# A change to a kernel

A Trainium2 kernel in raw Bass. Each change is traced through the code before it is run; then its result is given, and at the end why.

## The reference

~~~python
import numpy as np
import jax
import jax.numpy as jnp
def _softmax(x, axis=-1):
    return jax.nn.softmax(x, axis=axis)
def _gelu(x):
    return jax.nn.gelu(x, approximate=True)
def _silu(x):
    return jax.nn.silu(x)
def _sigmoid(x):
    return jax.nn.sigmoid(x)
def _layernorm(x, axis=-1, eps=1e-05):
    m = jnp.mean(x, axis=axis, keepdims=True)
    v = jnp.var(x, axis=axis, keepdims=True)
    return (x - m) / jnp.sqrt(v + eps)
def _scatter_add(tgt, idx, src, axis=0):
    return tgt.at[idx].add(src)
def _segment_sum(src, seg, n):
    return jax.ops.segment_sum(src, seg, n)
kernel_name = 'mk_xattn_ffn_d1_seqx_r4_8e1ab7'
def setup_inputs(seed: int=0):
    np.random.seed(seed)
    _w = jnp.asarray
    def _rec_inputs():
        import jax
        import jax.numpy as jnp
        _rk = jax.random.key(seed)
        x = 4.136e-05 + 0.9999 * jax.random.normal(jax.random.fold_in(_rk, 1), (64, 256, 256), jnp.float32)
        _lenS = 256 - jax.random.randint(jax.random.fold_in(_rk, 7), (64,), 0, max(1, 256 // 4) + 1, jnp.int32)
        _lenS2 = 120 - jax.random.randint(jax.random.fold_in(_rk, 8), (64,), 0, max(1, 120 // 4) + 1, jnp.int32)
        _ctx_1024P = jax.random.normal(jax.random.fold_in(_rk, 11), (64, 16, 256), jnp.float32)
        _ctx_1024c = jax.random.dirichlet(jax.random.fold_in(_rk, 511), 0.3 * jnp.ones((16,), jnp.float32), (64, 120))
        _ctx_1024t = jnp.einsum('bsk,bkd->bsd', _ctx_1024c, _ctx_1024P)
        _ctx_1024t = _ctx_1024t * jax.lax.rsqrt(jnp.mean(jnp.square(_ctx_1024t)) + 1e-12) * 0.953939
        ctx_1024 = 7.22013e-05 + 1.00017 * (_ctx_1024t + 0.3 * jax.random.normal(jax.random.fold_in(_rk, 611), (64, 120, 256), jnp.float32))
        return (x, ctx_1024)
    x, ctx_1024 = _rec_inputs()
    def _L0_xattn_setup():
        import jax, jax.numpy as jnp
        import numpy as np
        D_MODEL = 256
        N_HEADS = 16
        D_HEAD = D_MODEL // N_HEADS
        LN_EPS = 1e-05
        def layer_norm(x, gamma, beta):
            mu = jnp.mean(x, axis=-1, keepdims=True)
            var = jnp.mean(jnp.square(x - mu), axis=-1, keepdims=True)
            return (x - mu) * jax.lax.rsqrt(var + LN_EPS) * gamma + beta
        key = jax.random.key(seed)
        ks = jax.random.split(key, 8)
        B, T = (4, 512)
        s = 1.0 / np.sqrt(D_MODEL)
        return {'encoder_seq': jax.random.normal(ks[0], (B, T, D_MODEL), jnp.float32), 'decoder_seq': jax.random.normal(ks[1], (B, T, D_MODEL), jnp.float32), 'Wq': jax.random.normal(ks[2], (D_MODEL, D_MODEL), jnp.float32) * s, 'bq': jnp.zeros((D_MODEL,), jnp.float32), 'Wk': jax.random.normal(ks[3], (D_MODEL, D_MODEL), jnp.float32) * s, 'bk': jnp.zeros((D_MODEL,), jnp.float32), 'Wv': jax.random.normal(ks[4], (D_MODEL, D_MODEL), jnp.float32) * s, 'bv': jnp.zeros((D_MODEL,), jnp.float32), 'ln_gamma': jnp.ones((D_MODEL,), jnp.float32), 'ln_beta': jnp.zeros((D_MODEL,), jnp.float32)}
    _L0_xattn_all = _L0_xattn_setup()
    _L0_xattn_in = {k: v for k, v in _L0_xattn_all.items() if k in ('Wq', 'bq', 'Wk', 'bk', 'Wv', 'bv', 'ln_gamma', 'ln_beta')}
    del _L0_xattn_all
    def _L0_ffn_setup():
        import jax, jax.numpy as jnp
        import numpy as np
        B, S, H, E = (2, 512, 256, 16)
        key = jax.random.key(seed)
        k0, k1, k2, k3 = jax.random.split(key, 4)
        tokens = jax.random.normal(k0, (B, S, H), dtype=jnp.float32)
        gate_w = jax.random.normal(k1, (E, H), dtype=jnp.float32) * H ** (-0.5)
        expert_w = jax.random.normal(k2, (E, H, H), dtype=jnp.float32) * H ** (-0.5)
        expert_b = jax.random.normal(k3, (E, H), dtype=jnp.float32) * 0.01
        return {'tokens': tokens, 'gate_w': gate_w, 'expert_w': expert_w, 'expert_b': expert_b}
    _L0_ffn_all = _L0_ffn_setup()
    _L0_ffn_in = {k: v for k, v in _L0_ffn_all.items() if k in ('gate_w', 'expert_w', 'expert_b')}
    del _L0_ffn_all
    return {'x': x, 'ctx_1024': ctx_1024, 'L0_xattn_Wq': _L0_xattn_in['Wq'], 'L0_xattn_bq': _L0_xattn_in['bq'], 'L0_xattn_Wk': _L0_xattn_in['Wk'], 'L0_xattn_bk': _L0_xattn_in['bk'], 'L0_xattn_Wv': _L0_xattn_in['Wv'], 'L0_xattn_bv': _L0_xattn_in['bv'], 'L0_xattn_ln_gamma': _L0_xattn_in['ln_gamma'], 'L0_xattn_ln_beta': _L0_xattn_in['ln_beta'], 'L0_ffn_gate_w': _L0_ffn_in['gate_w'], 'L0_ffn_expert_w': _L0_ffn_in['expert_w'], 'L0_ffn_expert_b': _L0_ffn_in['expert_b']}
def reference(x, ctx_1024, L0_xattn_Wq, L0_xattn_bq, L0_xattn_Wk, L0_xattn_bk, L0_xattn_Wv, L0_xattn_bv, L0_xattn_ln_gamma, L0_xattn_ln_beta, L0_ffn_gate_w, L0_ffn_expert_w, L0_ffn_expert_b):
    import jax
    import jax.numpy as jnp
    def _L0_xattn_ref(encoder_seq, decoder_seq, Wq, bq, Wk, bk, Wv, bv, ln_gamma, ln_beta):
        import jax, jax.numpy as jnp
        import numpy as np
        D_MODEL = 256
        N_HEADS = 16
        D_HEAD = D_MODEL // N_HEADS
        LN_EPS = 1e-05
        def layer_norm(x, gamma, beta):
            mu = jnp.mean(x, axis=-1, keepdims=True)
            var = jnp.mean(jnp.square(x - mu), axis=-1, keepdims=True)
            return (x - mu) * jax.lax.rsqrt(var + LN_EPS) * gamma + beta
        B, T_dec, _ = decoder_seq.shape
        T_enc = encoder_seq.shape[1]
        q = (decoder_seq @ Wq.T + bq).reshape(B, T_dec, N_HEADS, D_HEAD)
        k = (encoder_seq @ Wk.T + bk).reshape(B, T_enc, N_HEADS, D_HEAD)
        v = (encoder_seq @ Wv.T + bv).reshape(B, T_enc, N_HEADS, D_HEAD)
        scale = 1.0 / np.sqrt(D_HEAD)
        kv = jnp.einsum('bthd,bthe->bhde', k, v)
        att = jnp.einsum('bqhd,bhde->bqhe', q, kv) * scale
        att = att.reshape(B, T_dec, D_MODEL)
        return layer_norm(att + decoder_seq, ln_gamma, ln_beta)
    def _L0_ffn_ref(tokens, gate_w, expert_w, expert_b):
        import jax, jax.numpy as jnp
        import numpy as np
        B, S, H, E = (2, 512, 256, 16)
        b, s, h = tokens.shape
        logits = jnp.einsum('bsh,eh->bse', tokens, gate_w)
        weights = jax.nn.softmax(logits, axis=-1)
        top2_w, top2_idx = jax.lax.top_k(weights, 2)
        flat = tokens.reshape(b * s, h)
        flat_w = top2_w.reshape(b * s, 2)
        flat_idx = top2_idx.reshape(b * s, 2)
        y = jax.nn.relu(jnp.einsum('nh,edh->ned', flat, expert_w) + expert_b[None, :, :])
        sel = jnp.take_along_axis(y, flat_idx[:, :, None], axis=1)
        out = jnp.sum(sel * flat_w[:, :, None], axis=1)
        return out.reshape(b, s, h)
    x = x + _L0_xattn_ref(ctx_1024, _layernorm(x, axis=-1), L0_xattn_Wq, L0_xattn_bq, L0_xattn_Wk, L0_xattn_bk, L0_xattn_Wv, L0_xattn_bv, L0_xattn_ln_gamma, L0_xattn_ln_beta)
    x = x + _L0_ffn_ref(_layernorm(x, axis=-1), L0_ffn_gate_w, L0_ffn_expert_w, L0_ffn_expert_b)
    return x
_drawn_inputs = setup_inputs
def setup_inputs(seed=0):
    import zlib
    import numpy as np
    out = dict(_drawn_inputs(seed))
    spreads = {'L0_xattn_bq': (0.0, 0.1),
     'L0_xattn_bk': (0.0, 0.1),
     'L0_xattn_bv': (0.0, 0.1),
     'L0_xattn_ln_gamma': (1.0, 0.2),
     'L0_xattn_ln_beta': (0.0, 0.1)}
    factors = {'L0_ffn_expert_b': 38.448}
    for name, (base, spread) in spreads.items():
        noise = np.random.default_rng([zlib.crc32(name.encode()), seed]).standard_normal(out[name].shape)
        drawn = base * np.exp(spread * noise) if base else spread * noise
        out[name] = jnp.asarray(drawn.astype(out[name].dtype))
    for name, factor in factors.items():
        out[name] = (out[name] * factor).astype(out[name].dtype)
    return out
~~~

## The kernel

This version passes the check below. Parts that the changes do not touch are left out, as marked.

~~~python
from contextlib import ExitStack
import concourse.bass as bass
from concourse import mybir
F32 = mybir.dt.float32
F32R = mybir.dt.float32r
BF16 = mybir.dt.bfloat16
I32 = mybir.dt.int32
U32 = mybir.dt.uint32
ALU = mybir.AluOpType
ACT = mybir.ActivationFunctionType
AX_X = mybir.AxisListType.X
P = 128
NB, S, D = 64, 256, 256
SC = 120
NH = 16
E = 16
NT = S // P
KC = D // P
TOK = NB * S
SCALE = (D // NH) ** -0.5
EPS = 1e-5
W0_COL, W1_COL, S_COL, ID_COL, POS_COL, RANK_COL, E0_COL, E1_COL = range(D, D + 8)
ROW = D + 8
FULL = D + ROW
BINS = E // 2
REGION = TOK + P
MIDDLES = BINS * REGION
TILES = TOK // P + BINS
SPARE = (BINS + 1) * REGION
ROWS = SPARE + BINS * P
PAD_ID = TOK
OUT_ROWS = TOK + TILES * P
DUMP = TILES * P
BUMP = DUMP + 2 * E * P
LEAD, FILLS = 12, 34
V = 24
PAIRS = V // 2
FILL = TILES // FILLS
WHOLE_PAIRS = TOK // P // 2
TRIPS = (WHOLE_PAIRS + BINS) // PAIRS
MIXED = PAIRS - BINS
WARM_START, WARM_ATTEND, WARM_H2, WARM_GATE, WARM_TABLE, WARM_LOADS, WARM_BOUNDARY, WARM_ROWS = 12, 7, 4, 6, 21, 18, 18, 4
WARM_AFTER = 8
WE_PIECES = 8
ROW_CHUNKS = E * D // P
SLABS = 8
GROUP, GROUPS = 2, E // 2
SUM_STEP = SLABS + 2
FIRST_FOLD, FOLD_STEPS = SUM_STEP + 2, 3
FIRST_HEAD = FIRST_FOLD + FOLD_STEPS
SPLIT_PAIRS, PART_LAG = 8, 2
RB = 4
LOG_EXP_SET = 6
class Batch:
    def __init__(self, c):
        self.c = c
    def __sub__(self, n):
        return Batch(self.c - n)
    def __add__(self, n):
        return Batch(self.c + n)
    def exists(self):
        return 0 <= self.c < NB
    def times(self, k, plus=0):
        return k * self.c + plus
    def uses(self, bufs, k):
        return k * (self.c // bufs + 1)
    def buf(self, bufs):
        return self.c % bufs
def settle(eng, passed):
    eng.sem_inc(passed, 1)
def dense_steps(step, low, high):
    for s in range(low, high):
        step(Batch(s))
def expert_bodies(eng, body, k, peel_first=0, peel_last=0):
    for i in range(peel_first):
        body(k, i)
    with eng.Fori(peel_first, TRIPS - peel_last) as i:
        body(k, i)
    for i in range(TRIPS - peel_last, TRIPS):
        body(k, i)
def pair_number(k, i, j):
    return i * PAIRS + (k * TRIPS * PAIRS + j)
def mixed_pair(i, j):
    return isinstance(i, int) and i == TRIPS - 1 and MIXED <= j < PAIRS
def rows_loaded(k, i, j):
    n = j % PAIRS
    each_pass = 32 * TRIPS - 16 * (n >= MIXED)
    return i * 32 + (32 * (j // PAIRS) + 32 - 16 * mixed_pair(i, j) + k * each_pass - 16 * (k + 1) * (n == 0))
def put_count(k, i, j):
    n = j % PAIRS
    each_pass = 32 * TRIPS - 16 * (n >= MIXED - 1)
    return i * 32 + (32 * (j // PAIRS) + k * each_pass)
def first_trip(i):
    return isinstance(i, int) and i == 0
def table_reader(nc, eng, table, column, max_val):
    regs = [eng.alloc_register(f"column{column}_{n}") for n in range(V)]
    def read(k, i):
        count = min(P - i * V, V) if isinstance(i, int) else V
        row = column * 2 + k
        eng.load(regs[0:count], table[row:row + 1, bass.ds(i * V, count)])
        return [nc.snap(r, min_val=0, max_val=max_val[k]) for r in regs[0:count]]
    return read
def build(nc, x, ctx_t, wkv_t, wq_t, gate_t, we_t, we_slabs, bkv, be, bq, gamma, beta, out):
    bins = [nc.dram_tensor("bins0", [ROWS, ROW], F32, kind="Internal").ap(),
            nc.dram_tensor("bins1", [BUMP + TILES * P, FULL], F32, kind="Internal").ap()]
    be_dram = nc.dram_tensor("be_dram", [E * D], F32, kind="Internal").ap()
    with ExitStack() as ctx:
        def sb(name, shape, dt=F32):
            return ctx.enter_context(nc.sbuf_tensor(name, shape, dt))
        def ps(name, shape, dt=F32):
            return ctx.enter_context(nc.psum_tensor(name, shape, dt))
        def sem(name):
            return ctx.enter_context(nc.semaphore(name))
# ... lines 114 to 117 left out
        before = sb("before", [P, P], BF16)
# ... lines 119 to 141 left out
        zeros = sb("zeros", [P, 2 * D])
# ... lines 143 to 200 left out
        row_in = sb("row_in", [P, V, FULL])
        row_flat = row_in[:].rearrange("p v r -> p (v r)")
        wkv = row_flat[:, 0:4 * D].rearrange("p (c n) -> p c n", c=KC)
        slab_sum = row_flat[:, 4 * D:8 * D].rearrange("p (m j) -> p m j", m=ROW_CHUNKS)
        we_minus = row_flat[:, 8 * D:8 * D + KC * GROUP * D].rearrange("p (c n) -> p c n", c=KC)
# ... lines 206 to 253 left out
        s_prefill = sem("second_bins_filled")
# ... lines 255 to 291 left out
        s_oh = sem("onehot_ready")
        s_exp = sem("exps_ready")
        s_w0 = sem("first_weight_ready")
        s_w1 = sem("second_weight_ready")
        s_id = sem("ids_advanced")
        s_prk = sem("ranks_ready")
        s_pick = sem("rank_picked")
        s_pos = sem("positions_ready")
        s_end = sem("rank_ends_ready")
        s_tab = sem("table_step")
        s_found = sem("table_columns_ready")
        s_tt = sem("table_transposed")
        s_new = sem("new_rows_of_tiles_ready")
        s_spread = sem("new_rows_spread")
        s_bump = sem("repeated_rows_marked")
        s_table = sem("table_placed")
        s_in = [sem(f"row_pair_loaded{n}") for n in range(PAIRS)]
        s_in0 = sem("first_row_tile_loaded")
        s_prt0 = sem("first_row_tile_transposed")
        s_rhead0 = sem("first_row_tile_head_ready")
        s_rt0 = sem("first_row_tile_copied")
        s_py0 = sem("first_tile_multiplied")
        s_y0 = sem("first_tile_result_ready")
        s_loc0 = sem("first_second_position_step")
        s_sum0 = sem("first_tile_rows_summed")
        s_mixed = sem("mixed_tiles_found")
        s_weights = sem("mixed_weights_ready")
        s_mixed_loc = sem("mixed_second_position_step")
        s_half = sem("mixed_half_summed")
        s_prt = sem("row_pair_transposed")
        s_rhead = sem("row_heads_ready")
        s_rt = sem("row_pair_copied")
        s_py = sem("pair_multiplied")
        s_y = sem("pair_result_ready")
        s_loc = sem("second_position_step")
        s_part = [sem(f"partial_sums_loaded{n}") for n in range(SPLIT_PAIRS)]
        s_sum2 = sem("pair_rows_summed")
        s_put = [sem(f"pair_rows_put{n}") for n in range(PAIRS)]
        x_v = x.rearrange("(n p t) d -> n p t d", p=P, t=NT)
        def batch_of(view, b):
            return view[b.c]
        def pieces(step, each):
            return range(max(0, min(step * each, WE_PIECES)), max(0, min((step + 1) * each, WE_PIECES)))
        def piece(n):
            return slice(n * E * D // WE_PIECES, (n + 1) * E * D // WE_PIECES)
        def expert(e):
            return slice(e * D, (e + 1) * D)
        def group(g):
            return slice(g * GROUP * D, (g + 1) * GROUP * D)
        block = ctx.enter_context(nc.Block())
        @block.sync
        def _(sp):
            def load(b):
                n = b.buf(4)
                if b.c >= 4:
                    sp.wait_ge(s_xb, (b - 4).times(1, 1))
                    sp.wait_ge(s_h, (b - 4).times(1, 1))
                    sp.wait_ge(s_crest, (b - 4).times(1, 1))
                sp.dma_start(x_sb[:, n], batch_of(x_v, b)).then_inc(s_x[n], 16)
                sp.dma_start(c_sb[:, n], batch_of(ctx_t, b)).then_inc(s_c[n], 16)
            load(Batch(0))
            wkv_of = wkv_t.rearrange("(c p) n -> p c n", p=P)
            for c in range(KC):
                sp.dma_start(wkv[:, c, :], wkv_of[:, c, :]).then_inc(s_wkv[c], 16)
            sp.dma_start(wq[:], wq_t.rearrange("(c p) n -> p c n", p=P)).then_inc(s_wq, 16)
            load(Batch(1))
            sp.dma_start(bq_sb[:], bq).then_inc(s_wq, 16)
            sp.dma_start(kv_bias[:], bkv.partition_broadcast(SC)).then_inc(s_bkv, 16)
            sp.dma_start(beta_sb[:], beta.partition_broadcast(P)).then_inc(s_beta, 16)
            sp.dma_start(gamma_sb[:], gamma.partition_broadcast(P)).then_inc(s_gamma, 16)
            sp.dma_start(wg[:], gate_t.rearrange("(c p) n -> p c n", p=P)).then_inc(s_wg, 16)
            sp.dma_start(be_in[:], be.rearrange("(p n) -> p n", p=P)).then_inc(s_be_in, 16)
            load(Batch(2))
            load(Batch(3))
            sp.dma_start(slab_sum.rearrange("p m j -> p (m j)"), we_slabs[0]).then_inc(s_slab0, 16)
            def prepare_experts(step):
                if step == SUM_STEP + 1:
                    sp.wait_ge(s_less, 2)
                    sp.dma_start(be_dram.rearrange("(p m) -> p m", p=P), be_less[:, 1]).then_inc(s_ebd, 16)
                for n in pieces(step - 4, 1):
                    sp.dma_start(we[:, :, piece(n)],
                                 we_t.rearrange("(c p) n -> p c n", p=P)[:, :, piece(n)]
                                 ).then_inc(s_we[n // (WE_PIECES // 2)], 16)
                if step in (LEAD - 4, LEAD - 3):
                    q = step - (LEAD - 4)
                    spare = bins[0][SPARE + 4 * q * P:SPARE + 4 * (q + 1) * P, :].rearrange("(j p) d -> p j d", p=P)
                    sp.dma_start(spare[:, :, 0:D], zeros[:, 0:D].unsqueeze(1).to_broadcast([P, 4, D])
                                 ).then_inc(s_init, 16)
                    sp.dma_start(spare[:, :, D:ROW], pad_facts[:, 1, 4 * q:4 * q + 4, :]).then_inc(s_init, 16)
                if step == 0:
                    sp.wait_ge(s_const, 2)
                    ends = bins[0][REGION:REGION + MIDDLES, :].rearrange("(r n) d -> n r d", n=REGION)[0:P]
                    sp.dma_start(ends[:, :, 0:D], zeros[:, 0:D].unsqueeze(1).to_broadcast([P, BINS, D])
                                 ).then_inc(s_init, 16)
# ... lines 386 to 393 stand in the diff
                nxt = s + 4
                if nxt.exists():
                    load(nxt)
                if s.c < LEAD:
                    prepare_experts(s.c)
                if LEAD <= s.c < LEAD + FILLS:
                    fill_second(s.c - LEAD)
            dense_steps(step, 0, NB)
# ... lines 402 to 408 stand in the diff
            def mixed_rows(k):
                sp.wait_ge(s_mixed, 1)
                sp.load(mixed_regs, mixed_at[0:1, k, :])
                return [nc.snap(r, min_val=0, max_val=(ROWS - P, DUMP - P)[k]) for r in mixed_regs]
            def rows_of(k, i):
                firsts = first_rows(k, i)
                if isinstance(i, int) and i == TRIPS - 1:
                    firsts = firsts + [f for m in mixed_rows(k) for f in (m, None)]
                return firsts
            def load_first(k, i):
                firsts = rows_of(k, i)
                for j in range(1 if first_trip(i) else 0, PAIRS):
                    if not first_trip(i):
                        sp.wait_ge(s_put[j], put_count(k, i, j))
                    for t in range(1 if mixed_pair(i, j) else 2):
                        sp.dma_start(row_in[:, 2 * j + t, D:FULL], bins[k][bass.ds(firsts[2 * j + t], P), :]
                                     ).then_inc(s_in[j], 16)
            def load_second(k, i):
                firsts = rows_of(k, i)
                def load_part(j, low, high, landed):
                    for t in range(2 * j, 2 * j + (1 if mixed_pair(i, j) else 2)):
                        first = first_trip(i) and t == 0 and landed is s_in[0]
                        sp.dma_start(row_in[:, t, low:high], bins[k][bass.ds(firsts[t], P), low:high]
                                     ).then_inc(s_in0 if first else landed, 16)
                if first_trip(i):
                    for j in range(PAIRS):
                        sp.wait_ge(s_put[j], put_count(1, 0, j))
                    for j in range(SPLIT_PAIRS + PART_LAG):
                        if j < SPLIT_PAIRS:
                            load_part(j, D, FULL, s_in[j])
                        if j >= PART_LAG:
                            load_part(j - PART_LAG, 0, D, s_part[j - PART_LAG])
                    for j in range(SPLIT_PAIRS, PAIRS):
                        load_part(j, 0, FULL, s_in[j])
                else:
                    for j in range(PAIRS):
                        sp.wait_ge(s_sum2, pair_number(k, i, j) - PAIRS + 1)
                        load_part(j, 0, FULL, s_in[j])
            expert_bodies(sp, load_first, 0, peel_first=1, peel_last=1)
            expert_bodies(sp, load_second, 1, peel_first=1, peel_last=1)
            for j in range(PAIRS):
                sp.wait_ge(s_put[j], put_count(2, 0, j))
        @block.gpsimd
        def _(pool):
            steps = [0]
            def done(ins):
                steps[0] += 1
                ins.then_inc(s_step, 1)
                pool.wait_ge(s_step, steps[0])
            done(pool.memset(ident[:], 0.0))
            pool.affine_select(out=ident[:], in_=ident[:], compare_op=ALU.not_equal, fill=1.0, base=0,
                               pattern=[[-1, P]], channel_multiplier=1).then_inc(s_ident, 1)
            done(pool.memset(ones_bf[:], 1.0))
            done(pool.memset(ones_row[:], 1.0))
            done(pool.memset(minus_ones[:], -1.0))
            done(pool.affine_select(out=before[:], in_=ones_bf[:], compare_op=ALU.is_gt, fill=0.0, base=0,
                                    pattern=[[1, P]], channel_multiplier=-1))
            done(pool.affine_select(out=not_before[:], in_=ones_bf[:], compare_op=ALU.is_ge, fill=0.0, base=0,
                                    pattern=[[-1, P]], channel_multiplier=1))
            def context_rest(b):
                pool.wait_ge(s_chead, b.times(1, 1))
                if b.c >= 2:
                    pool.wait_ge(s_pkv, (b - 2).times(1, 1))
                pool.tensor_tensor(c_rest[:, b.buf(2)], c_sb[:, b.buf(4)],
                                   c_head[:, b.buf(2)].bitcast(F32),
                                   ALU.subtract).then_inc(s_crest, 1)
            context_rest(Batch(0))
            G = D // NH
            mask = head_mask[:].rearrange("p c (g j) -> p c g j", j=G)
            done(pool.memset(head_mask[:], SCALE))
            done(pool.affine_select(out=mask, in_=mask, compare_op=ALU.is_ge, fill=0.0, base=0,
                                    pattern=[[0, KC], [-G, P // G], [0, G]], channel_multiplier=1))
            pool.affine_select(out=mask, in_=mask, compare_op=ALU.is_ge, fill=0.0, base=G - 1,
# ... lines 482 to 510 left out
            def make_pads():
                pool.wait_ge(s_const, 1)
                done(pool.memset(zeros[:], 0.0))
                done(pool.memset(pad_facts[:], 0.0))
                done(pool.memset(pad_facts[:, :, :, E1_COL - D], -1.0))
                number = pad_facts[:].bitcast(I32)
                done(pool.iota(number[:, :, :, RANK_COL - D], [[E * P, 2], [P, E]], base=DUMP, channel_multiplier=1))
# ... lines 518 to 527 left out
            def add_bias(g):
                if g == 0:
                    pool.wait_ge(s_ebd, 16)
                pool.wait_ge(s_we[g // (GROUPS // 2)], 16 * WE_PIECES // 2)
                if g >= 2:
                    pool.wait_ge(s_fold[g % 2], 16 * (g // 2))
                pool.dma_start(we[:, :, group(g)],
                               be_dram[group(g)].partition_broadcast(P).unsqueeze(1).to_broadcast([P, KC, GROUP * D]),
                               accum_op=ALU.add).then_inc(s_fold[g % 2], 16)
            def subtract_heads(g):
                pool.wait_ge(s_wminus, GROUP * (g + 1))
                pool.dma_start(we[:, :, group(g)], we_minus, accum_op=ALU.add).then_inc(s_wrest, 16)
            def step(s):
# ... lines 541 to 544 left out
                    context_rest(s + 1)
                if s.exists():
                    n = s.buf(2)
                    pool.wait_ge(s_x[s.buf(4)], s.uses(4, 16))
                    pool.tensor_tensor(x_beta[:, n], x_sb[:, s.buf(4)],
                                       beta_sb[:].unsqueeze(1).to_broadcast([P, NT, D]),
                                       ALU.add).then_inc(s_xb, 1)
                if s.c == 0:
                    make_pads()
                f = s - 3
                if f.exists():
                    r = rows[:, f.buf(4)]
                    if f.c >= 4:
                        pool.wait_ge(s_row[f.buf(4)], (f - 4).uses(4, 32))
                        ids = r[:, :, ID_COL].bitcast(I32)
                        pool.tensor_tensor(ids, ids, id_step[:], ALU.add).then_inc(s_id, 1)
                    pool.wait_ge(s_topi, f.times(1, 1))
                    pool.tensor_copy(r[:, :, E1_COL], top_i[:, f.buf(2), :, 1]).then_inc(s_e1, 1)
                    if f.c < NB - 1:
                        pool.wait_ge(s_w0, f.times(1, 1))
                        pool.tensor_tensor(r[:, :, W1_COL], r[:, :, W0_COL], exps[:, :, E + 1], ALU.mult).then_inc(s_w1, 1)
                    if f.c >= 4:
                        pool.wait_ge(s_id, (f - 4).times(1, 1))
                    pool.wait_ge(s_w1, f.times(1, 1))
                    pool.wait_ge(s_e1, f.times(1, 1))
                    pool.wait_ge(s_pos, f.times(1, 1))
                    if f.c == 0:
                        pool.wait_ge(s_init, 32)
                    for t in range(NT):
                        pool.indirect_dma_start(
                            out=bins[0], in_=r[:, t, :],
                            out_offset=bass.IndirectOffsetOnAxis(
                                ap=r[:, t, POS_COL:POS_COL + 1].bitcast(I32), axis=0),
                            in_offset=None).then_inc(s_row[f.buf(4)], 16)
                if 0 <= s.c < SLABS - 1:
                    add_slab(s.c + 1)
                g, n = divmod(s.c - FIRST_FOLD, FOLD_STEPS)
                if 0 <= g < GROUPS and n == 0:
                    add_bias(g)
                for g in range(GROUPS):
# ... lines 585 to 591 stand in the diff
                    if not first:
                        pool.wait_ge(s_sum2, pair_number(k, i, j) + 1)
                        settle(pool, s_passed)
                    last = isinstance(i, int) and i == TRIPS - 1
                    for t in range(2 * j, 2 * j + (1 if last and j >= MIXED - 1 else 2)):
                        if first:
                            pool.wait_ge(s_sum2 if t else s_sum0, pair_number(k, i, j) + 1 if t else k + 1)
                            settle(pool, s_passed)
                        pool.indirect_dma_start(
                            out=bins[1] if k == 0 else out, in_=row_in[:, t, :] if k == 0 else y[:, t, :],
                            out_offset=bass.IndirectOffsetOnAxis(ap=put_at[:, t:t + 1], axis=0),
                            in_offset=None).then_inc(s_put[j], 16)
            expert_bodies(pool, put, 0, peel_first=1, peel_last=1)
            expert_bodies(pool, put, 1, peel_first=1, peel_last=1)
        @block.tensor
        def _(pe):
            def keep_warm(bank, times):
                for _ in range(times):
                    pe.matmul(bank[:, 0:2 * D], ones_bf[:], idle[:], start=True, stop=True)
            def start_ranks():
                pe.wait_ge(s_const, 1)
                pe.matmul(ps_rank[:, 0:NT * 2 * E], ones_row[:], bin_base[0:1].rearrange("o t c e -> o (t c e)"),
                          start=True, stop=False, skip_group_check=True).then_inc(s_rank0, 1)
            pe.wait_ge(s_zero, 2)
            for _ in range(WARM_START):
                pe.matmul(ps_q[0][:], idle[:, 0:P], idle[:], start=True, stop=True)
            pe.wait_ge(s_ident, 1)
            def project_kv(s):
                pe.wait_ge(s_crest, s.times(1, 1))
                if s.c >= 1:
                    pe.wait_ge(s_kv, (s - 1).times(1, 1))
                for c in range(KC):
# ... lines 624 to 677 left out
            def gate(b):
                pe.wait_ge(s_h2t, b.times(1, 1))
                pe.wait_ge(s_m, (b + 2).times(1, 1) if (b + 2).exists() else NB)
                if b.c >= NB - 2:
# ... lines 682 to 710 left out
            def step(s):
                draining = s.c >= NB
                if (s - 1).exists():
                    attend(s - 1)
                if draining:
                    keep_warm(ps_kv, WARM_ATTEND if s.c == NB else WARM_GATE)
# ... lines 717 to 734 left out
            dense_steps(step, 0, NB + 3)
            close_ranks(Batch(NB - 1)).then_inc(s_end, 1)
# ... lines 737 to 742 left out
            def transpose_tile(j, t, bank):
                for c in range(KC):
                    at = D + c * P
                    mm = pe.transpose(bank[:, t, c, :],
                                      row_in[:, 2 * (j % PAIRS) + t, at:at + P], ident[:])
                return mm
            def transpose_rows(k, i, j):
                pe.wait_ge(s_in[j % PAIRS], rows_loaded(k, i, j))
                mm = transpose_tile(j, 0, ps_rt[j % RB])
                if not mixed_pair(i, j):
# ... lines 753 to 757 left out
            def offsets(k, i):
                at = places(k, i)
                if isinstance(i, int) and i == TRIPS - 1:
# ... lines 761 to 771 left out
            def products_tile(j, t, at, bank):
                return products_with(j, t, bass.ds(at[2 * j + t], D), bank[:, t, :])
            def products(k, i, j, at):
                pe.wait_ge(s_rt, pair_number(k, i, j) + 1)
                bank = ps_y[j % YB]
                if mixed_pair(i, j):
                    for o in range(2):
                        mm = products_with(j, 0, bass.ds(at[2 * j + o], D), bank[:, o, :])
# ... lines 780 to 783 left out
            def first_pair(k, at, bank):
                pe.wait_ge(s_in0, 16 * (k + 1))
                transpose_tile(0, 0, first_rt[0]).then_inc(s_prt0, 1)
                pe.wait_ge(s_in[0], rows_loaded(k, 0, 0))
# ... lines 788 to 794 left out
            def multiply(k, i):
                at = first_at if first_trip(i) else offsets(k, i)
                for j in range(PAIRS):
                    starting = first_trip(i) and j < 2
                    ending = isinstance(i, int) and i == TRIPS - 1 and j >= PAIRS - 2
                    if not starting and not ending:
                        transpose_rows(k, i, j + 2)
                    if not (first_trip(i) and j == 0):
# ... lines 803 to 807 left out
            pe.wait_ge(s_wrest, 16 * GROUPS)
# ... lines 809 to 815 left out
        @block.scalar
        def _(act):
# ... lines 818 to 880 left out
            def step(s):
# ... lines 882 to 906 left out
                g, n = divmod(s.c - FIRST_HEAD, 2 * GROUP)
                if 0 <= g < GROUPS:
                    e = g * GROUP + n % GROUP
                    if n < GROUP:
                        act.wait_ge(s_fold[g % 2], 16 * (g // 2 + 1))
                        act.activation(we_head[:, :, expert(e)], we[:, :, expert(e)], ACT.Copy).then_inc(s_whead, 1)
                    else:
# ... lines 914 to 916 left out
                        act.activation(we_minus[:, :, expert(e % GROUP)], we_head[:, :, expert(e)].bitcast(F32),
                                       ACT.Copy, scale=-1.0).then_inc(s_wminus, 1)
            dense_steps(step, -1, NB + 3)
            for n in range(4):
                act.wait_ge(s_row[n], 32 * (NB // 4))
# ... lines 922 to 925 left out
            for t, landed in enumerate((s_in0, s_in[0])):
                at = nc.snap(first_regs[t], min_val=0, max_val=ROWS - P)
                act.dma_start(row_in[:, t, D:FULL], bins[0][bass.ds(at, P), :]).then_inc(landed, 16)
            def head_rows(k, i, j):
                number = pair_number(k, i, j)
                act.wait_ge(s_prt, number + 1)
                if not (isinstance(number, int) and number < RB):
                    act.wait_ge(s_py, number + 1 - RB)
                tiles = slice(0, 1 if mixed_pair(i, j) else 2)
                act.activation(row_head[:, j % RB, tiles], ps_rt[j % RB][:, tiles], ACT.Copy).then_inc(s_rhead, 1)
            def weigh_tile(k, j, t, bank):
                out_of, w = bank[:, t, :], D + (W0_COL, W1_COL)[k]
                return act.activation(out_of, out_of, ACT.Relu, scale=row_in[:, 2 * (j % PAIRS) + t, w:w + 1])
            def weigh(k, i, j):
                act.wait_ge(s_py, pair_number(k, i, j) + 1)
                bank = ps_y[j % YB]
                if mixed_pair(i, j):
# ... lines 943 to 950 left out
            def first_pairs(k):
                number = pair_number(k, 0, 0)
                act.wait_ge(s_prt0, k + 1)
                if k == 1:
                    act.wait_ge(s_py, number + 1 - RB)
                act.activation(row_head[:, 0, 0], first_rt[0][:, 0], ACT.Copy).then_inc(s_rhead0, 1)
                act.wait_ge(s_prt, number + 1)
# ... lines 958 to 961 left out
                act.wait_ge(s_py, number + 1)
# ... lines 963 to 966 left out
            def choice(k, i):
                if first_trip(i):
                    first_pairs(k)
                for j in range(4 if first_trip(i) else 0, PAIRS):
                    head_rows(k, i, j)
                    weigh(k, i, j - 2)
            for k in range(2):
                expert_bodies(act, choice, k, peel_first=2, peel_last=1)
                for j in range(PAIRS - 2, PAIRS):
                    weigh(k, TRIPS - 1, j)
        @block.vector
        def _(dve):
# ... lines 979 to 987 left out
            def copy_scores(b):
# ... lines 989 to 991 left out
                dve.tensor_tensor(scores, logits, rstd[:, 2, b.buf(2), :].unsqueeze(2).to_broadcast([P, NT, E]),
# ... lines 993 to 997 left out
            def score_gaps(b):
                dve.wait_ge(s_top, b.times(1, 1))
                dve.tensor_tensor(gaps[:], scores_top[:, :, 0:E + 2], top[:, :, 0:1].to_broadcast([P, NT, E + 2]),
# ... lines 1001 to 1007 left out
            def mark_experts(b):
                dve.wait_ge(s_topi, b.times(1, 1))
                dve.tensor_tensor(onehot[:, b.buf(2)], iota_e[:].unsqueeze(1).unsqueeze(1).to_broadcast([P, NT, 2, E]),
                                  top_i[:, b.buf(2), :, 0:2].unsqueeze(3).to_broadcast([P, NT, 2, E]),
# ... lines 1012 to 1031 left out
            def place(b):
# ... lines 1033 to 1035 left out
                with nc.allow_low_precision(reason="one whole number of each sum is not zero"):
# ... lines 1037 to 1073 left out
            def centre_gate():
                dve.wait_ge(s_gsum, 1)
                dve.scalar_tensor_tensor(out=wg_centred[:], in0=ps_fold[:, 0:E].unsqueeze(1).to_broadcast([P, KC, E]),
# ... lines 1077 to 1085 left out
            def step(s):
# ... lines 1087 to 1144 left out
                if f.c == NB - 1:
# ... lines 1146 to 1148 left out
            dense_steps(step, -1, NB + 3)
# ... lines 1150 to 1185 left out
            done(dve.scalar_tensor_tensor(out=shift[:, 0, 0:E], in0=before_e[:, 0], scalar=-float(P),
                                          in1=shift[:, 0, 0:E], op0=ALU.mult, op1=ALU.add),
                 dve.tensor_tensor(reached[:], tile_no[:].unsqueeze(2).to_broadcast([P, 2, E]), upto, ALU.is_ge))
# ... lines 1189 to 1194 left out
            done(dve.scalar_tensor_tensor(out=found[:, 0], in0=tile_no[:].to_broadcast([P, 2]),
# ... lines 1196 to 1208 left out
            dve.tensor_scalar(new_rows, slack[:].to_broadcast([P, P]), float(P), float(P), ALU.add,
# ... lines 1210 to 1222 left out
            for o, side in enumerate((ALU.is_lt, ALU.is_ge)):
                i = dve.tensor_tensor(masks[:, :, o], tile_no[:].unsqueeze(2).to_broadcast([P, 2, BINS]), cut[:], side)
# ... lines 1225 to 1230 left out
            def rest_rows(k, i, j):
                dve.wait_ge(s_rhead, pair_number(k, i, j) + 1)
                tiles = slice(0, 1 if mixed_pair(i, j) else 2)
                dve.tensor_tensor(row_rest[:, j % RB, tiles], ps_rt[j % RB][:, tiles],
                                  row_head[:, j % RB, tiles].bitcast(F32), ALU.subtract).then_inc(s_rt, 1)
            def locate(tiles, first, done, at):
                many = len(range(tiles.start, tiles.stop, tiles.step or 1))
                facts = row_in[:, tiles, D:FULL]
                here, worth = marks[:, 0, 0:many], marks[:, 1, 0:many]
                dve.tensor_tensor(here, iota_e[:].unsqueeze(1).to_broadcast([P, many, E]),
                                  facts[:, :, E1_COL:E1_COL + 1].to_broadcast([P, many, E]), ALU.is_equal).then_inc(done, 1)
                dve.wait_ge(done, at + 1)
                dve.tensor_tensor(worth, here, base1[:].unsqueeze(1).to_broadcast([P, many, E]),
# ... lines 1244 to 1250 left out
                dve.tensor_tensor(put_at[:, tiles], there[:, 0:many], bump[:, bass.ds(first, many)], ALU.max)
            def mixed_pairs(k, j):
                bins = slice(j - 1 - MIXED, j + 1 - MIXED)
                tiles = slice(2 * j - 2, 2 * j + 1, 2)
                w = D + (W0_COL, W1_COL)[k]
                dve.tensor_tensor(mixed_weights[:, :, bins],
                                  row_in[:, tiles, w].unsqueeze(1).to_broadcast([P, 2, 2]),
                                  masks[:, k, :, bins], ALU.mult).then_inc(s_weights, 1)
                if k == 0:
                    locate(tiles, P + j - 1 - MIXED, s_mixed_loc, 4 * (j - 1 - MIXED) // 2)
            def sum_tile(j, t, bank):
                slot = 2 * (j % PAIRS) + t
                return dve.scalar_tensor_tensor(out=row_in[:, slot, 0:D], in0=row_in[:, slot, D:2 * D],
                                                scalar=row_in[:, slot, D + S_COL:D + S_COL + 1],
                                                in1=bank[:, t, :], op0=ALU.subtract, op1=ALU.add)
            def place_pair(j):
                pair = slice(2 * j, 2 * j + 2)
                dve.tensor_copy(put_at[:, pair], row_in[:, pair, D + ID_COL].bitcast(I32))
            def sum_rows(k, i, j):
                number = pair_number(k, i, j)
                dve.wait_ge(s_y, number + 1)
                if mixed_pair(i, j):
                    bank, slot = ps_y[j % YB], 2 * j
                    if k == 0:
                        total = row_in[:, slot, 0:D]
                        half = sum_tile(j, 0, bank)
                    else:
                        dve.wait_ge(s_put[j], put_count(k, i, j))
                        dve.tensor_copy(put_at[:, slot:slot + 1], row_in[:, slot, D + ID_COL:D + ID_COL + 1].bitcast(I32))
                        total = y[:, slot]
                        half = dve.tensor_tensor(total, bank[:, 0, :], row_in[:, slot, 0:D], ALU.add)
                    half.then_inc(s_half, 1)
                    dve.wait_ge(s_half, k * BINS + j - MIXED + 1)
                    at = dve.tensor_tensor(total, bank[:, 1, :], total, ALU.add)
                elif k == 0:
                    sum_tile(j, 0, ps_y[j % YB])
                    at = sum_tile(j, 1, ps_y[j % YB])
                else:
                    if isinstance(number, int) and number < TRIPS * PAIRS + SPLIT_PAIRS:
                        dve.wait_ge(s_part[j], 32)
                    if not (isinstance(number, int) and number < (TRIPS + 1) * PAIRS):
                        dve.wait_ge(s_put[j % PAIRS], put_count(k, i, j))
                    out_of = ps_y[j % YB]
                    j = j % PAIRS
                    pair = slice(2 * j, 2 * j + 2)
                    place_pair(j)
                    at = dve.tensor_tensor(y[:, pair], out_of[:], row_in[:, pair, 0:D], ALU.add)
                at.then_inc(s_sum2, 1)
            def first_pairs(k):
                number = pair_number(k, 0, 0)
                def sum_one(t):
                    if k == 0:
                        return sum_tile(0, t, first_y[t])
                    return dve.tensor_tensor(y[:, t], first_y[t][:, t, :], row_in[:, t, 0:D], ALU.add)
                for t, (headed, rested, count) in enumerate(((s_rhead0, s_rt0, k + 1), (s_rhead, s_rt, number + 1))):
                    dve.wait_ge(headed, count)
                    dve.tensor_tensor(row_rest[:, 0, t], first_rt[t][:, t], row_head[:, 0, t].bitcast(F32),
                                      ALU.subtract).then_inc(rested, 1)
                if k == 0:
                    locate(slice(0, 2), 0, s_loc0, 0)
                else:
                    dve.wait_ge(s_part[0], 32)
                    place_pair(0)
                dve.wait_ge(s_y0, k + 1)
                sum_one(0).then_inc(s_sum0, 1)
                rest_rows(k, 0, 1)
                dve.wait_ge(s_y, number + 1)
                sum_one(1).then_inc(s_sum2, 1)
                if k == 0:
                    locate(slice(2, 4), 2, s_loc0, 4)
                rest_rows(k, 0, 2)
                sum_rows(k, 0, 1)
                rest_rows(k, 0, 3)
                if k == 0:
                    locate(slice(4, 8), 4, s_loc, 0)
            def choice(k, i):
                if first_trip(i):
                    first_pairs(k)
                for j in range(4 if first_trip(i) else 0, PAIRS):
                    rest_rows(k, i, j)
                    if j % 2 == 1 and mixed_pair(i, j):
                        mixed_pairs(k, j)
                    elif k == 0 and j % 2 == 1:
                        locate(slice(2 * j - 2, 2 * j + 2), i * V + (2 * j - 2), s_loc,
                               i * (4 * PAIRS // 2) + (4 * (j // 2) - 4))
                    sum_rows(k, i, j - 2)
            for k in range(2):
                expert_bodies(dve, choice, k, peel_first=1, peel_last=1)
                for j in range(PAIRS - 2, PAIRS):
                    sum_rows(k, TRIPS - 1, j)
def kernel(**inputs):
    import numpy as np
    import concourse.bacc as bacc
    from concourse.bass_utils import run_bass_kernel_spmd
    g = {n.replace("L0_xattn_", "").replace("L0_ffn_", ""): np.asarray(v) for n, v in inputs.items()}
    c = np.ascontiguousarray
    arrays = {
        "x": c(g["x"].reshape(TOK, D)),
        "ctx_t": c(g["ctx_1024"].transpose(0, 2, 1).reshape(NB, KC, P, SC).transpose(0, 2, 1, 3)),
# ... lines 1350 to 1367 left out
    return r.results[0]["out_rows"][0:TOK].reshape(NB, S, D)
~~~

## The check

Each version is built for the chip and then run in the instruction-level simulator with its race detector on. The run must end, and the outputs must be finite and agree with the reference within bounds. A version can fail by a data race, a semaphore race, a deadlock, NaN or inf, wrong values, a read of memory that it has not written, or a refusal by the build. The simulator fills memory that was never written with NaN and refuses most reads of bytes that still belong to an earlier tile.

## Change 1, to the kernel above

~~~diff
--- before.py
+++ after.py
@@ -386,8 +386,6 @@
                     sp.dma_start(ends[:, :, D:ROW], pad_facts[:, 0, BINS:2 * BINS, :]).then_inc(s_init, 16)
             def fill_second(n):
                 rows1 = bins[1][n * FILL * P:(n + 1) * FILL * P, :].rearrange("(n p) d -> p n d", p=P)
-                sp.dma_start(rows1[:, :, 0:2 * D], zeros[:].unsqueeze(1).to_broadcast([P, FILL, 2 * D])
-                             ).then_inc(s_prefill, 16)
                 sp.dma_start(rows1[:, :, 2 * D:FULL], tile_facts[:, n * FILL:(n + 1) * FILL, :]
                              ).then_inc(s_prefill, 16)
             def step(s):
@@ -402,7 +400,7 @@
             for n in range(4):
                 sp.wait_ge(s_row[n], 32 * (NB // 4))
             sp.wait_ge(s_init, 2 * 16 * 3)
-            sp.wait_ge(s_prefill, 2 * 16 * FILLS)
+            sp.wait_ge(s_prefill, 16 * FILLS)
             sp.wait_ge(s_table, 1)
             first_rows = table_reader(nc, sp, table, 0, [ROWS - P, DUMP - P])
             mixed_regs = [sp.alloc_register(f"mixed_{n}") for n in range(BINS)]
@@ -585,7 +583,7 @@
                     if s.c == FIRST_HEAD + 2 * GROUP * (g + 1):
                         subtract_heads(g)
             dense_steps(step, 0, NB + 3)
-            pool.wait_ge(s_prefill, 2 * 16 * FILLS)
+            pool.wait_ge(s_prefill, 16 * FILLS)
             def put(k, i):
                 for j in range(PAIRS):
                     first = first_trip(i) and j == 0
~~~

### Trace

1. The diff, in order.
 - `fill_second`: the DMA from `zeros` into `rows1[:, :, 0:2 * D]` goes, with its +16 on `s_prefill`. It touched `bins[1]`, columns 0 to 511. The DMA of `tile_facts` into columns `2 * D:FULL` (512 to 519) stays.
 - Sync: the wait on `s_prefill` falls from `2 * 16 * FILLS` to `16 * FILLS`.
 - Pool: the wait before `put` falls in the same way.

2. The semaphore count. TILES = 16384/128 + 8 = 136, FILLS = 34, FILL = 4. `fill_second` runs for s.c from 12 to 45, so 34 calls, each now adding 16, which makes 544. Both waits ask for 16 * 34 = 544, which is the full total, so no partial set of completions meets them. The Trainium skill's page on DMA bandwidth and descriptors says only the full count means that all data landed, and the full count is what is awaited. No deadlock and no early pass.

3. Is the order between the remaining fill and the scatters still kept? `pool.wait_ge(s_prefill, 16 * FILLS)` stands before `put(0, ...)`, so `tile_facts` land before any scatter into `bins[1]`. This closes the write-write question on columns 512 to 519. Columns 0 to 511 now have only the scatter as writer.

4. Who else writes columns 0 to 511 of `bins[1]`? In the printed lines, only `pool.indirect_dma_start(out=bins[1] if k == 0 else out, in_=row_in[:, t, :] ...)`. It writes whole rows of FULL = 520 columns, at rows `put_at[:, t:t+1]`. So a row of `bins[1]` has columns 0 to 511 written only if some row of the first pass is scattered there.

5. How many rows does the scatter reach below DUMP = 136 * 128 = 17408? There are TOK = 16384 real rows, each with one second position. Padding rows carry `E1_COL` = -1 (`pad_facts[:, :, :, E1_COL - D], -1.0`), so `here` in `locate` is zero everywhere for them, and their `RANK_COL` is an iota with `base=DUMP`. That indicates that pads go to DUMP and above. `ALU.max` with `bump` sends repeated rows up too, by the name `s_bump`, "repeated_rows_marked", and the constant `BUMP = DUMP + 2 * E * P`. The middle of `locate` is left out, but the sum of rank and base for a pad has no lower term visible. So at most 16384 distinct rows below 17408 are written, and at least 1024 rows keep columns 0 to 511 unwritten.

6. Are such rows read? `load_second` issues, for TRIPS = 72/12 = 6 trips of 12 pairs, two tiles a pair, save for the last BINS = 8 pairs with one: 144 - 8 = 136 tiles, 17408 rows. On trip 0, pair 0 reads `bins[1][bass.ds(firsts[t], P), D:FULL]`, and two pairs later columns 0 to D; pairs 8 to 11 and the later trips read `0:FULL`. The first row is at most `DUMP - P`, so every read lies inside 0 to 17407. The last trip adds the 8 mixed tiles through `mixed_rows(1)`.

7. Could overlap of tiles avoid the gaps? The tables that give `firsts` are in left-out lines, so exact starts are not shown. The names of slack and new rows hint that some tiles overlap. Avoiding every gap would need all 136 tiles to cover only real rows. Yet the kept fill writes `tile_facts` over all 136 tiles, which serves just rows that no token fills. Mixed tiles join the remainders of two experts, and their sums are hardly all multiples of 128.

8. What follows from the read? A gap row gives columns 512 to 519 from `tile_facts`, but columns 0 to 511 never written, which the simulator holds as NaN or counts as unwritten. The DMA read comes first. After it `transpose_tile` takes columns D to 2D into the PE, and `y = ... + row_in[:, pair, 0:D]` takes columns 0 to D. Such rows would go to padding ids, beyond TOK, so real output values need not change, but the read itself is met earlier.

9. Weighing. Counts and ordering close in steps 2 and 3. The fault is the lost first writer of columns 0 to 511 of padding rows in `bins[1]`, met at a DMA of `load_second`. NaN in the arithmetic would come only after that read. The forecast is a read of never-written memory; the doubt is the unseen tables.

Verdict before the run: it reads memory that it has not written, or goes out of bounds (chance of passing: 7 in 100).

### Result

The version produced NaN or inf.

~~~text
NonfiniteError: bins1 has 19712 nan elements, 58.333333333333336%
~~~

## Why change 1 failed

Another version passed the same check. Against the failing version (the hunks that bear on the fault; 6 others are left out):

~~~diff
--- before.py
+++ after.py
@@ -386,6 +387,8 @@
                     sp.dma_start(ends[:, :, D:ROW], pad_facts[:, 0, BINS:2 * BINS, :]).then_inc(s_init, 16)
             def fill_second(n):
                 rows1 = bins[1][n * FILL * P:(n + 1) * FILL * P, :].rearrange("(n p) d -> p n d", p=P)
+                sp.dma_start(rows1[:, :, 0:2 * D], zeros[:].unsqueeze(1).to_broadcast([P, FILL, 2 * D])
+                             ).then_inc(s_prefill, 16)
                 sp.dma_start(rows1[:, :, 2 * D:FULL], tile_facts[:, n * FILL:(n + 1) * FILL, :]
                              ).then_inc(s_prefill, 16)
             def step(s):
@@ -394,13 +397,13 @@
                     load(nxt)
                 if s.c < LEAD:
                     prepare_experts(s.c)
-                if LEAD <= s.c < LEAD + FILLS:
-                    fill_second(s.c - LEAD)
+                if s.c in FILL_STEPS:
+                    fill_second(FILL_STEPS.index(s.c))
             dense_steps(step, 0, NB)
             for n in range(4):
                 sp.wait_ge(s_row[n], 32 * (NB // 4))
             sp.wait_ge(s_init, 2 * 16 * 3)
-            sp.wait_ge(s_prefill, 16 * FILLS)
+            sp.wait_ge(s_prefill, 2 * 16 * FILLS)
             sp.wait_ge(s_table, 1)
             first_rows = table_reader(nc, sp, table, 0, [ROWS - P, DUMP - P])
             mixed_regs = [sp.alloc_register(f"mixed_{n}") for n in range(BINS)]
@@ -576,14 +569,12 @@
                             in_offset=None).then_inc(s_row[f.buf(4)], 16)
                 if 0 <= s.c < SLABS - 1:
                     add_slab(s.c + 1)
-                g, n = divmod(s.c - FIRST_FOLD, FOLD_STEPS)
-                if 0 <= g < GROUPS and n == 0:
-                    add_bias(g)
-                for g in range(GROUPS):
-                    if s.c == FIRST_HEAD + 2 * GROUP * (g + 1):
-                        subtract_heads(g)
+                if s.c in BIAS_STEPS:
+                    add_bias(BIAS_STEPS.index(s.c))
+                if s.c in REST_STEPS:
+                    subtract_heads(REST_STEPS.index(s.c))
             dense_steps(step, 0, NB + 3)
-            pool.wait_ge(s_prefill, 16 * FILLS)
+            pool.wait_ge(s_prefill, 2 * 16 * FILLS)
             def put(k, i):
                 for j in range(PAIRS):
                     first = first_trip(i) and j == 0
~~~

The deleted DMA from `zeros` was the only whole-range writer of columns 0 to 511 of `bins[1]`. What remains is the scatter `out=bins[1] if k == 0 else out`, which reaches only rows that receive a token: at most 16384 of the 17408 below `DUMP`.

The message fits one read. 19712 elements at 58.33% gives 33792 in all, which is 128 × 264: one tile loaded by `load_part(j, D, FULL, s_in[j])`, a first-trip read of pairs 0 to 7. 19712 = 77 × 256, likely 77 rows whose columns 256 to 511 were never written; the last eight columns hold `tile_facts`. Which tile is not named. The rule comes from the text of the check and the message: never-written memory is NaN, and this read is checked for it.

In the repair, the restored `zeros` DMA and both waits at `2 * 16 * FILLS` cure it; they write the bytes and await them. They are the passing kernel's lines too.

For a chip it is unclear: the lines writing the padding ids are left out, and `out_rows` is cut at `TOK`.

The trace in hindsight. The forecast found the right event, a read of never-written rows in `load_second`, but the check reports it as NaN, not as the forecast class. Steps 5 and 6 decided it: 17408 − 16384 = 1024 rows at the least without a writer, and reads of 136 whole tiles that lie inside rows 0 to 17407.

34 × 16 = 544, 144 − 8 = 136 and 136 × 128 = 17408 hold. Step 9's "read of never-written memory" named the fault but misjudged its report: the NaN check fires on that same read.

Step 7 rested on left-out tables and names, as did step 5 on the rest of `locate`; the NaN elements in a tile read from `bins1` settle the doubt about overlap. That padding rows go beyond `TOK`, in step 8, remains a guess.

To carry over. When a change removes a pre-fill of a DRAM buffer, count the rows the remaining scatter can reach against the rows read back as whole tiles. In this check, expect the unwritten rows of a DMA's float32 DRAM source, as `bins1` is here, to be reported as NaN at the read itself.
